# A change to a kernel

A Trainium2 kernel in raw Bass. Each change is traced through the code before it is run; then its result is given, and at the end why.

## The inputs

The reference program's inputs, by name, type and shape:

~~~text
L0_attn_x: float32 [4, 512, 512]
L0_attn_Wq: float32 [512, 512]
L0_attn_bq: float32 [512]
L0_attn_Wk: float32 [512, 512]
L0_attn_bk: float32 [512]
L0_attn_Wv: float32 [512, 512]
L0_attn_bv: float32 [512]
L0_attn_Wo: float32 [512, 512]
L0_attn_bo: float32 [512]
L0_ffn_SU_ug: float32 [512]
L0_ffn_SU_dp: float32 [2048]
L0_ffn_Wscale_ug: float32 [4096]
L0_ffn_Wscale_dp: float32 [512]
L0_ffn_W_up: float32 [2048, 512]
L0_ffn_W_gate: float32 [2048, 512]
L0_ffn_W_down: float32 [512, 2048]
L0_c: float32 [4, 512]
L0_wmod: float32 [512, 3072]
~~~

## The kernel

This version passes the check below. Parts that the changes do not touch are left out, as marked.

~~~python
from contextlib import ExitStack
import numpy as np
import concourse.bass as bass
from concourse import mybir
F32 = mybir.dt.float32
F32R = mybir.dt.float32r
ALU = mybir.AluOpType
ACT = mybir.ActivationFunctionType
AX = mybir.AxisListType
P = 128
B = 4
T = 512
H = 512
NT = T // P
KB = H // P
NH = 16
HS = H // NH
HG = P // HS
G = NH // HG
U = HG * NT
# ... lines 21 to 42 left out
def hadamard(n):
    h = np.ones((1, 1), np.float32)
    while h.shape[0] < n:
        h = np.block([[h, h], [h, -h]])
    return h.astype(np.float32)
def build_program(nc, a, stop=4):
    ctx = ExitStack()
    def sem(name):
        return ctx.enter_context(nc.semaphore(name))
    def dram(name, shape):
        return nc.dram_tensor(name, shape, F32, kind="Internal").ap()
    with ctx:
        out_gate_d = dram("out_gate_d", (B, H))
        attn_d = dram("attn_d", (B, G, P, T))
        ga_d = dram("ga_d", (B, 2 * H))
        x1_d = dram("x1_d", (B, NT, P, H))
        wd_d = dram("wd_d", (KB, P, INTER))
        def keep(name, shape, dt=F32):
            return ctx.enter_context(nc.sbuf_tensor(name, shape, dt))
        ident = keep("ident", [P, P])
        had = keep("had", [P, P], F32R)
        cols = keep("cols", [P, R_N])
        modc = keep("modc", [P, 4, KB, B])
        ffn_scale = keep("ffn_scale", [P, 2, IB])
        neg_half = keep("neg_half", [P, NT])
        bank = [ctx.enter_context(nc.psum_tensor(f"bank{i}", [P, 512], F32)) for i in range(8)]
        pair_w = [keep(f"pair_w_{part}", [P, KB, H], F32R) for part in ("hi", "lo")]
        pair_x = [keep(f"pair_x_{part}", [P, KB, T], F32R) for part in ("hi", "lo")]
        mod_acc_at = nc.sbuf_base
        mod_acc = keep("mod_acc", [P, H])
        tile_a = keep("tile_a", [P, 4, H])
        tile_b = keep("tile_b", [P, 4, H])
        arena_at = nc.sbuf_base
        arena = keep("arena", [P, 4 * NT, H])
# ... lines 77 to 83 stand in the diff
        if stop >= 3:
            h2_hi = keep("h2_hi", [P, KB, B * T], F32R)
            h2_lo = keep("h2_lo", [P, KB, B * T], F32R)
            raw_ug = keep("raw_ug", [P, 2, EB, H])
            raw_dn = keep("raw_dn", [P, KB, EB * P])
            wd_t_hi = keep("wd_t_hi", [P, H], F32R)
            tensors = dict(
                ident=ident, had=had, cols=cols, modc=modc, neg_half=neg_half, attn_d=attn_d, mod_acc=mod_acc,
                out_gate_d=out_gate_d, x1_d=x1_d, wd_d=wd_d, ffn_scale=ffn_scale, h2_hi=h2_hi, h2_lo=h2_lo,
# ... lines 93 to 105 stand in the diff
            return ctx.enter_context(nc.sbuf_tensor(name, shape, dt))
        w_hi, w_lo = ([t["pair_w"][part]] + [sb(f"w{n}_{name}", [P, KB, H], F32R) for n in "kv"]
                      for part, name in enumerate(("hi", "lo")))
        rope = [sb(f"rope_{n}", [P, T]) for n in ("cos", "sin")]
        xt = t["tile_a"]
        stats = sb("stats", [P, NT, 6])
        mean_var = sb("mean_var", [P, NT, 2])
        var_eps = sb("var_eps", [P, NT])
        rstd = sb("rstd", [P, NT])
        ht_f = sb("ht_f", [P, 2, T])
        ht = (t["pair_x"], t["pair_o"])
        qk_raw = sb("qk_raw", [P, 2, T])
        qk_swap = sb("qk_swap", [P, 2, T])
        qk_rot = sb("qk_rot", [P, 2, 2, T])
        bv_wide = sb("bv_wide", [P, H])
        v_sb = t["arena"][:, 2 * NT:4 * NT, :].rearrange("p (i t) n -> p i t n", i=2)
        probs = sb("probs", [P, HG, T])
        probs_t = [sb(f"probs_t{pair}", [P, HG, 2 * (pair + 1), 2 * P]) for pair in range(2)]
        neg_max = sb("neg_max", [P, 2, U])
        row_sum = sb("row_sum", [P, 2, U])
        row_inv = sb("row_inv", [P, U])
        inv_wide = sb("inv_wide", [P, NT, HG, HS])
        inv_t = sb("inv_t", [P, T])
        attn_out = sb("attn_out", [P, 2, T])
        rows = sb("rows", [P, P])
        had_raw = sb("had_raw", [P, P])
        silu_c = sb("silu_c", [P, KB, HS])
        mod_w = t["tile_b"]
        wdn = sb("wdn", [P, 2, INTER])
        wo_raw = mod_w
        gab = t["gab"]
        out_scale = gab[:, 2, :]
        ot_parts = ((w_hi[2], w_lo[2]), (w_hi[1], w_lo[1]), t["pair_o"], t["pair_w"])
        ot_raw = [t["tile_a"][:]] + [wdn[:, i, :].rearrange("p (k n) -> p k n", k=KB) for i in range(2)]
        wo_hi, wo_lo = t["pair_x"]
        mod_w01 = wdn[:].rearrange("p i (k n) -> p (i k) n", n=2 * H)
        s_bank, turn_bank, pr, vo = bank[0:HG], bank[HG:HG + 2], bank[6], bank[7]
        names = ("w_loaded0 w_loaded1 w_loaded2 head_loaded0 head_loaded1 tables_loaded w_split_hi w_split_lo v_split head_hi head_lo x_loaded stats_done aggr_done "
                 "vareps_done rstd_done normed pr_done qk_free v_free bv_loaded turned turn_free ht_hi_done ht_split swapped "
                 "sin_done cos_done rotated sc_done neg_max_done "
                 "exp_done masked av_done vo_free inv_done wide_done attn_stored0 attn_stored1 "
                 "ot_loaded0 ot_loaded1 ot_loaded2 ot_hi_done0 ot_hi_done1 ot_hi_done2 ot_hi_done3 "
                 "ot_split0 ot_split1 ot_split2 ot_split3 x0_loaded x1_loaded x2_loaded x_ready gab_loaded "
                 "o_free o_added x1_stored0 wo_loaded wo_hi_done wo_split out_scale_loaded gate_chain gates_ready "
                 "gates_stored ident_loaded rows_loaded scale_rows_loaded mod_loaded had_loaded cols_psum cols_done silu_done c_zero "
                 "mod_psum mod_rows modc_psum modc_done bias_scaled scale_done mod_added "
# ... lines 152 to 158 stand in the diff
                 raw_b[:, 1, :].rearrange("p (k n) -> p k n", k=KB))
        w_rest = (slice(P, H), slice(P, H), slice(0, H))
        x_by_batch = a["L0_attn_x"].rearrange("b (t p) h -> b p t h", p=P)
        GA, GB = slice(0, B), slice(3 * HS, 3 * HS + B)
        gate, gate_size = ht_f[:, 0, :], ht_f[:, 1, :]
        wd_rows = a["L0_ffn_W_down"].rearrange("(k p) n -> k p n", p=P)
        mod_rows_by_block = a["L0_wmod"].rearrange("(k p) (i n) -> k p i n", p=P, n=H)[:, :, 2:6, :]
        M = B * G
        NORM_AT = {(0, 1): (1, 0), (0, 2): (1, 1), (0, 3): (1, 2), (1, 0): (1, 3)}
        for nb in range(2, B):
            m0 = (nb - 1) * G
            NORM_AT.update({(m0 - 1, 2): (nb, 0), (m0 - 1, 3): (nb, 1), (m0, 0): (nb, 2), (m0, 2): (nb, 3)})
        MOD_AT = {(1, 3): 0, (2, 3): 1, (5, 3): 2, (6, 3): 3}
        def projections(m, q):
            if m == 0:
                return ((("k", 1, 0, 12), ("v", 0, 0, 12)), (("v", 1, 0, 12), ("v", 2, 0, 12)),
                        (("v", 3, 0, 12),), (("q", 2, 0, 12),))[q]
            if m == M - 1:
                return (("o", 3, 0, 9), ("o", 3, 9, 12), ("o", 4, 0, 12), ("o", 5, 0, 12))[q],
            last = {M - 3: (("q", M - 1), ("o", 0)), M - 2: (("o", 1), ("o", 2))}.get(m, (("v", m + 3), ("q", m + 2)))
            return (("k", m + 1, 0, 9), ("k", m + 1, 9, 12), last[0] + (0, 12), last[1] + (0, 12))[q],
        FLY_LEVELS, FLY_PIECES = 4, 4
        FLIES = FLY_LEVELS * FLY_PIECES
        FLY_AT = {}
        for k in range(KB):
            rounds = [(3 * k + i, q) for i in range(3) for q in range(NT) if (0, 2) <= (i, q) <= (2, 2)]
            for at in rounds:
                done = sum(len(pieces) for block, pieces in FLY_AT.values() if block == k)
# ... lines 187 to 191 left out
        PROJECTED = {use: i + 1 for i, use in enumerate(
# ... lines 193 to 199 left out
        def turn_uses():
            yield from (("norm", 0, kb) for kb in range(KB))
            for m in range(M):
                b, g = divmod(m, G)
                for q in range(NT):
                    u0 = m * U + q * HG
# ... lines 206 to 218 left out
            yield from (("probs", M * U - 2), ("probs", M * U - 1), ("inv", M - 1))
# ... lines 220 to 227 left out
        @block.sync
        def _(sp):
# ... lines 230 to 249 left out
            def load_ot(b):
                for i in range(2):
                    sp.wait_ge(s[f"attn_stored{i}"], 16 * (b + 1) * G // 2)
                sp.dma_start(ot_raw[b], t["attn_d"][b].rearrange("g p t -> p g t")).then_inc(s[f"ot_loaded{b}"], 16)
            def load_gates(b):
                sp.dma_start(gab[:, 2 * (b % 2):2 * (b % 2) + 2, :].rearrange("p i n -> p (i n)"),
                             t["ga_d"][b].partition_broadcast(P)).then_inc(s["gab_loaded"], 16)
# ... lines 257 to 265 left out
            for m in range(M):
                b, g = divmod(m, G)
# ... lines 268 to 275 left out
                if m == G:
# ... lines 277 to 297 left out
                if m == 13:
                    sp.wait_ge(s["ot_split0"], KB)
                    sp.dma_start(x_home(t, 2), x_by_batch[2]).then_inc(s["x2_loaded"], 16)
# ... lines 301 to 309 left out
            sp.wait_ge(s["o_added"], NT)
            sp.dma_start(t["x1_d"][0].rearrange("t p h -> p t h"), x_home(t, 0)).then_inc(s["x1_stored0"], 16)
            sp.wait_ge(s["x_ready"], NT)
            load_gates(2)
            sp.wait_ge(s["x1_stored0"], 16)
            sp.wait_ge(s["x2_loaded"], 16)
            sp.wait_ge(s["gab_loaded"], 16 * 3)
            sp.wait_ge(s["had_loaded"], 16)
        @block.tensor
        def _(pe):
            def project(kind, m, lo, hi):
                w, b = "qkvo".index(kind), m // G
                cs = slice(m % G * P, (m % G + 1) * P)
# ... lines 323 to 327 left out
                if lo == 0:
# ... lines 329 to 334 left out
                    elif (kind, m) == ("k", M - 1):
                        pe.wait_ge(s["o_free"], 1)
                    elif kind == "o" and m < 2:
                        pe.wait_ge(s["qk_free"], qk_freed("qk"[m], M - 1))
                    elif kind == "o" and m < 6:
                        pe.wait_ge(s["o_free"], m)
                    elif kind == "o":
                        pe.wait_ge(s["exp_done"], M * U)
# ... lines 343 to 360 left out
                for i in range(lo, hi):
# ... lines 362 to 364 left out
                    if kind == "v" and m and m % G == 0 and i % 3 == 0:
# ... lines 366 to 370 left out
                if hi == len(passes):
                    ins.then_inc(s["pr_done"], 1)
# ... lines 373 to 395 left out
            def scores(m, q):
                if m or q:
                    pe.wait_ge(s["exp_done"], m * U + q * HG)
# ... lines 399 to 405 left out
            def sums(m, pair):
# ... lines 407 to 409 left out
                pe.wait_ge(s["v_free"], (m // G + 1) * NT)
                pe.wait_ge(s["masked"], m * U + 2 * (pair + 1) * HG)
                for j in range(end + 1):
                    skip = P if j == end else 0
                    for h in range(HG):
                        hs = slice(h * HS, (h + 1) * HS)
                        ins = nc.tensor.matmul(vo[hs, 2 * pair * P + skip:2 * (pair + 1) * P], v_sb[:, m // G % 2, j, m % G * P + h * HS:m % G * P + (h + 1) * HS],
                                               probs_t[pair][:, h, j, skip:2 * P], start=j == 0, stop=j == end)
                ins.then_inc(s["av_done"], 1)
            def probs_transposes(uu):
                pe.wait_ge(s["exp_done"], uu + 1)
                out = turn_into("probs", uu)
                for j in range(uu % U // HG + 1):
# ... lines 423 to 450 left out
            for m in range(M):
                b, g = divmod(m, G)
                for q in range(NT):
                    u0 = m * U + q * HG
# ... lines 455 to 484 left out
            probs_transposes(M * U - 2)
            probs_transposes(M * U - 1)
# ... lines 487 to 491 left out
        @block.scalar
        def _(act):
# ... lines 494 to 524 left out
            def evac_qk(m, which):
                act.wait_ge(s["pr_done"], PROJECTED["qk"[which], m])
                if m:
                    act.wait_ge(s["rotated"], 2 * (m - 1) + which + 1)
                col = (R_BQ, R_BK)[which] + m % G
# ... lines 530 to 541 left out
            def evac_probs(uu):
                m, u = divmod(uu, U)
# ... lines 544 to 557 left out
            def exponent(uu):
                m, u = divmod(uu, U)
# ... lines 560 to 576 left out
            for m in range(M):
                b, g = divmod(m, G)
                for q in range(NT):
                    u0 = m * U + q * HG
# ... lines 581 to 603 left out
            for h in range(HG):
                evac_probs(M * U - HG + h)
            act.wait_ge(s["pr_done"], PROJECTED["k", M - 1])
            act.wait_ge(s["ot_loaded2"], 16)
            for kb in range(KB):
                if kb == 1:
                    evac_inv(M - 1)
                nc.scalar.activation(ot_parts[2][0][:, kb, :], ot_raw[2][:, kb, :], ACT.Copy).then_inc(s["ot_hi_done2"], 1)
        @block.vector
        def _(dve):
# ... lines 614 to 638 left out
            def split_norm(b, kb):
                if b >= 2 and kb == 0:
                    dve.wait_ge(s["pr_done"], PROJECTED["k", (b - 1) * G - 1])
# ... lines 642 to 657 left out
            def add_v_bias(n):
                dve.wait_ge(s["pr_done"], PROJECTED["v", n])
# ... lines 660 to 663 left out
            def inverse(m):
                dve.wait_ge(s["exp_done"], (m + 1) * U)
# ... lines 666 to 705 left out
            def split_wo_hi(kb):
                if kb == 0:
                    dve.wait_ge(s["wo_loaded"], 16)
                    dve.wait_ge(s["pr_done"], PROJECTED["k", 3 * G - 1])
                nc.vector.tensor_copy(wo_hi[:, kb, :], wo_raw[:, kb, :]).then_inc(s["wo_hi_done"], 1)
            def split_ot_hi(b, kb):
                if kb == 0:
                    dve.wait_ge(s["pr_done"], PROJECTED[("v", "k", "k", "q")[b], M - 1])
                    if b < B - 1:
                        dve.wait_ge(s[f"ot_loaded{b}"], 16)
                if b == B - 1:
                    dve.wait_ge(s["vo_free"], b * G + kb + 1)
                raw = ot_raw[b][:, kb, :] if b < B - 1 else attn_out[:, kb % 2, :]
                nc.vector.tensor_copy(ot_parts[b][0][:, kb, :], raw).then_inc(s[f"ot_hi_done{b}"], 1)
            def gate_output(i):
                dve.wait_ge(s["pr_done"], PROJECTED["o", i])
                if i == 0:
                    dve.wait_ge(s["gab_loaded"], 16 * 2)
                if i >= 2:
                    dve.wait_ge(s["o_added"], i - 1)
                out = s_bank[i - 6] if i >= 6 else pr
                nc.vector.tensor_tensor(ht_f[:, i % 2, :], out[:], gab[:, 2 * (i // NT), :], ALU.mult).then_inc(s["o_free"], 1)
            def add_output(i):
                dve.wait_ge(s["o_free"], i + 1)
                dve.wait_ge(s["x_ready"], i + 1)
                x = x_home(t, i // NT)[:, i % NT, :]
                nc.vector.tensor_tensor(x, x, ht_f[:, i % 2, :], ALU.add).then_inc(s["o_added"], 1)
# ... lines 733 to 776 left out
            for m in range(M):
                b, g = divmod(m, G)
                ahead = b < B - 1
                for q in range(NT):
                    u0 = m * U + q * HG
# ... lines 782 to 797 left out
                    if q == 1:
# ... lines 799 to 808 left out
                        if m == G + 1:
# ... lines 810 to 888 left out
        @block.gpsimd
        def _(pool):
# ... lines 891 to 918 left out
            def add_bias(i):
                pool.wait_ge(s[f"x{i // NT}_loaded"], 16)
                if i == 0:
                    pool.wait_ge(s["gab_loaded"], 16 * 2)
                x = x_home(t, i // NT)[:, i % NT, :]
                nc.gpsimd.tensor_tensor(x, x, gab[:, 2 * (i // NT) + 1, :], ALU.add).then_inc(s["x_ready"], 1)
            def mask(uu):
                u = uu % U
# ... lines 927 to 929 left out
                nc.gpsimd.affine_select(out=v, in_=v, compare_op=ALU.is_ge, fill=0.0, base=0,
                                        pattern=[[1, P]], channel_multiplier=-1).then_inc(s["masked"], 1)
# ... lines 932 to 955 left out
            for m in range(M):
                b, g = divmod(m, G)
                for q in range(NT):
                    u0 = m * U + q * HG
                    if (m, q) == (0, 1):
                        power(1)
                    if b < B - 2 and (g, q) == (2, 2):
                        power(b + 2)
                    if u0:
                        mask(u0 - 4)
                        mask(u0 - 3)
                    if m < M - 1:
                        (rope_cos, rope_add)[q % 2](m + 1, q // 2)
                    if u0:
                        mask(u0 - 2)
                        mask(u0 - 1)
                    if (m, q) in FLY_AT:
                        k, pieces = FLY_AT[m, q]
                        for i in pieces:
                            fly(k, i)
                    for kb in POOL_WO.get((m, q), ()):
                        split_wo_lo(kb)
                    for of, kb in POOL_OT.get((m, q), ()):
                        split_ot_lo(of, kb)
                    for i in POOL_X.get((m, q), ()):
                        add_bias(i)
            for h in range(HG):
                mask(M * U - HG + h)
            split_ot_lo(3, 2)
            for kb in range(KB):
                split_ot_lo(2, kb)
def weight_step(nc, t, wd_t, j, out):
    if j < 2 * EB:
        which, ib = divmod(j, EB)
        for kb in range(KB):
            ins = nc.tensor.transpose(out[:, kb * P:(kb + 1) * P], t["raw_ug"][:, which, ib, kb * P:(kb + 1) * P],
                                      t["ident"][:])
    elif j % 2 == 0:
        ib = j // 2 - EB
        for ht in range(KB):
            ins = nc.tensor.transpose(out[:, ht * P:(ht + 1) * P], t["raw_dn"][:, ht, ib * P:(ib + 1) * P], t["ident"][:])
    else:
        for i, part in enumerate(wd_t):
            ins = nc.tensor.matmul(out[:], t["had"][:], part, start=i == 0, stop=i == 1)
    return ins
def weight_parts(wd_t, slot, j):
    if j < 2 * EB:
        which, ib = divmod(j, EB)
        return [w[:, which, :, ib * P:(ib + 1) * P] for w in slot[0:2]]
    if j % 2 == 0:
        return wd_t
    return [w[:, j // 2 - EB, :] for w in slot[2:4]]
def weight_source(j, out):
    return out[:].rearrange("p (k n) -> p k n", k=KB) if j < 2 * EB else out[:]
def slice_rows(a, t):
# ... lines 1011 to 1017 stand in the diff
            return ctx.enter_context(nc.sbuf_tensor(name, shape, dt))
        wo_hi, wo_lo = t["pair_x"]
        ot_parts = {2: t["pair_o"], 3: t["pair_w"]}
        wd_t = [t["wd_t_hi"][:], nc.alloc_sbuf_tensor_at("wd_t_lo", [P, H], F32R, offset=t["mod_acc_at"])[:]]
        gab = t["gab"]
        act_f = sb("act_f", [P, 2, T])
        gated = act_f
        z_at = nc.sbuf_base
        z_even = sb("z", [P, KB, T])[:]
        wdn1 = [nc.alloc_sbuf_tensor_at(f"wdn1_{part}", [P, EB, H], F32R, offset=z_at + i * EB * H * 4)
                for i, part in enumerate(("hi", "lo"))]
        table = sb("table", [P, NT])
        stats = sb("stats2", [P, NT, 6])
        mean_var = sb("mean_var2", [P, B, NT, 2])
        var_eps = sb("var_eps2", [P, B, NT])
        rstd = sb("rstd2", [P, B, NT])
        shift = sb("shift2", [P, B, NT])
        z = (z_even, t["arena"][:, 0:NT, :]) * 2
        z2 = (t["tile_b"][:], t["arena"][:, NT:2 * NT, :], t["tile_a"][:], t["arena"][:, NT:2 * NT, :])
        ACC_AT = (2, 3, 1, 0)
        def acc(b, tt):
            return t["arena"][:, ACC_AT[b] * NT + tt, :]
        def acc_of(b):
            return t["arena"][:, ACC_AT[b] * NT:(ACC_AT[b] + 1) * NT, :]
        slots = [t["slot0"], [w[:].rearrange("p a n -> p (a n)").rearrange("p (w k n) -> p w k n", w=2, k=KB)
                              for w in t["pair_w"]] + wdn1]
        act_hi, act_lo = (x[:].rearrange("p (a i) t -> p a i t", a=2) for x in t["pair_x"])
        out_gate, last_y = (gab[:, 2 * i:2 * i + 2, :] for i in range(2))
        turned = t["tile_b"][:, 0:2, :]
        x1 = (t["tile_a"], t["tile_b"])
        o_bank, t_bank = bank[0:2], bank[6:8]
        h_bank = bank[4:8]
        modc_bank = bank[2:4]
        prep0_bank = bank[2:4] * 2 + bank[0:2] * 2
        g_bank, u_bank, prep_bank = bank[0:2], bank[2:4], bank[7]
        def y_place(i):
            n = i - B * NT
            if n < 0:
                return bank[4 + i % 2], i - 2
            return bank[4 + n % 3], i - 3 if n > 2 else (i - 2, i - 2, -1)[n]
        names = ("x3_loaded gab_loaded x_ready o_psum o_free o_added "
                 "stats_done aggr_done vareps_done rstd_done shift_done normed tr_psum tr_free "
                 "x1_stored1 x1_stored2 x1_stored3 fly1 fly2 h_psum hi_done h_free "
                 "modc_psum modc_chain ug0_loaded dn0_loaded prep0_psum prep0_hi prep0_lo "
                 "ug_loaded dn_loaded turned prep_psum prep_hi prep_lo g_psum u_psum silu_done "
# ... lines 1063 to 1069 stand in the diff
        fs = t["ffn_scale"]
        x_by_batch = a["L0_attn_x"].rearrange("b (t p) h -> b p t h", p=P)
        x1_by_batch = t["x1_d"].rearrange("b t p h -> b p t h")
        out_by_batch = a["out"].rearrange("b (t p) h -> b p t h", p=P)
        up_blocks, gate_blocks = (a[n].rearrange("(e j i) (k a c) -> e a i k j c", e=NE, i=SQ, k=KB, a=QD)
                                  for n in ("L0_ffn_W_up", "L0_ffn_W_gate"))
        down_blocks = t["wd_d"].rearrange("k (f i) (e g a c) -> e a g i k f c", i=SQ, e=NE, g=EB, a=QD)
        raw_ug = t["raw_ug"][:].rearrange("p w i n -> p w (i n)").rearrange("p w (k j c) -> p w k j c", k=KB, c=SQ)
        raw_dn = t["raw_dn"][:].rearrange("p k n -> p (k n)").rearrange("p (g k f c) -> p g k f c", g=EB, k=KB, c=SQ)
        JB = P // SQ
        def o_tile(i):
            return (i // NT - 2) * NT + i % NT
        def turn_source(j):
            if j < 2 * EB:
                which, ib = divmod(j, EB)
                return raw_ug[:, which, :, ib * JB:(ib + 1) * JB, :]
            return raw_dn[:, j // 2 - EB, :, :, :]
        def turn_number(e, j):
            return (e - 1) * 3 * EB + (j if j < 2 * EB else EB + j // 2)
        def is_turned(j):
            return j < 2 * EB or j % 2 == 0
        def step_source(e, j):
            if not is_turned(j):
                return prep_bank[:]
            out = turned[:, turn_number(e, j) % 2, :]
            return out.rearrange("p (k n) -> p k n", k=KB) if j < 2 * EB else out
        def steps_at(e, j):
            if e == LAST:
                return ()
            return ((), (), (0,), (1,), (2,), (3, 4), (5, 6), (7,))[j] if e == 0 else (j,)
        def order():
            for e in range(NE):
                for j in range(BE):
                    downs = []
                    if e == 0:
                        downs = {4: [0], 5: [1], 6: [2]}.get(j, [])
                    elif j % EB == 0:
                        downs.append(e * B + j // EB - 1)
                    if e == LAST and j == BE - EB:
                        downs = []
                    if e == LAST and j == BE - 1:
                        downs.append(NE * B - 2)
                    yield e, j, downs
        @block.sync
        def _(sp):
            up_rows, gate_rows, down_cols = slice_rows(a, t)
            sp.dma_start(gab[:, 2:4, :].rearrange("p i n -> p (i n)"), t["ga_d"][3].partition_broadcast(P)).then_inc(
                s["gab_loaded"], 16)
            sp.dma_start(t["x1_d"][1].rearrange("t p h -> p t h"), x_home(t, 1)).then_inc(s["x1_stored1"], 16)
            sp.dma_start(x_home(t, 3), x_by_batch[3]).then_inc(s["x3_loaded"], 16)
            sp.dma_start(t["raw_ug"][:, 0, :, :], up_rows[0]).then_inc(s["ug0_loaded"], 16)
            sp.dma_start(t["raw_ug"][:, 1, :, :], gate_rows[0]).then_inc(s["ug0_loaded"], 16)
            sp.dma_start(t["raw_dn"][:], down_cols[0]).then_inc(s["dn0_loaded"], 16)
            def load(e):
                for which, blocks in enumerate((up_blocks, gate_blocks)):
                    for q in range(QD):
                        sp.dma_start(raw_ug[q * SQ:(q + 1) * SQ, which, :, :, :], blocks[e, q]).then_inc(s["ug_loaded"], 16)
            def load_down(e):
                for q in range(QD):
                    for g in range(EB):
                        sp.dma_start(raw_dn[q * SQ:(q + 1) * SQ, g, :, :, :], down_blocks[e, q, g]).then_inc(s["dn_loaded"], 16)
            for i in range(2 * NT, 4 * NT):
                b, tt = divmod(i, NT)
                if i == 14:
                    sp.wait_ge(s["prep0_psum"], 2 * EB)
                    load(1)
                sp.wait_ge(s["o_added"], o_tile(i) + 1)
                sp.dma_start(t["x1_d"][b, tt], x_home(t, b)[:, tt, :]).then_inc(s[f"x1_stored{b}"], 16)
            for b in range(2):
                sp.dma_start(out_gate[:, b, :], t["out_gate_d"][b].partition_broadcast(P)).then_inc(s[f"og_loaded{b}"], 16)
            for b in (2, 3):
                sp.wait_ge(s[f"x1_stored{b}"], 16 * NT)
# ... lines 1142 to 1145 left out
            for e in range(2, NE):
                sp.wait_ge(s["turned"], turn_number(e - 1, 2 * EB - 1) + 1)
                load(e)
                sp.wait_ge(s["turned"], turn_number(e, 0))
                load_down(e)
            sp.wait_ge(s["prep_lo"], LAST * WEIGHT_STEPS)
            sp.dma_start(x1[1][:], x1_by_batch[1]).then_inc(s["x1_loaded1"], 16)
            for b in range(1, B):
                sp.wait_ge(s["acc_based"], b * NT)
                if b + 1 < B:
                    sp.dma_start(x1[(b + 1) % 2][:], x1_by_batch[b + 1]).then_inc(s[f"x1_loaded{(b + 1) % 2}"], 16)
                sp.wait_ge(s["out_done"], b * NT)
                sp.dma_start(out_by_batch[b - 1], acc_of(b - 1)).then_inc(s["out_stored"], 16)
                if b + 1 < B:
                    sp.dma_start(out_gate[:, (b + 1) % 2, :], t["out_gate_d"][b + 1].partition_broadcast(P)).then_inc(
                        s[f"og_loaded{(b + 1) % 2}"], 16)
            for tt in range(NT):
                sp.wait_ge(s["out_done"], (B - 1) * NT + tt + 1)
                sp.dma_start(out_by_batch[B - 1][:, tt, :], acc(B - 1, tt)).then_inc(s["out_stored"], 16)
            sp.wait_ge(s["out_stored"], 16 * (B - 1 + NT))
        @block.tensor
        def _(pe):
            def output(i):
                b, tt = divmod(i, NT)
                hi, lo = ot_parts[b]
                ts = slice(tt * P, (tt + 1) * P)
                n = o_tile(i)
                if n >= 2:
                    pe.wait_ge(s["o_free"], n - 1)
                for kb in range(KB):
                    for part, (ot_, wo_) in enumerate(((hi, wo_hi), (lo, wo_hi), (hi, wo_lo))):
                        ins = nc.tensor.matmul(o_bank[n % 2][:], ot_[:, kb, ts], wo_[:, kb, :],
                                               start=kb == 0 and part == 0, stop=kb == KB - 1 and part == 2)
                ins.then_inc(s["o_psum"], 1)
            def transposes(b):
                for kb in range(KB):
                    n = b * KB + kb
                    if n >= 2:
                        pe.wait_ge(s["tr_free"], n - 1)
                    if b in (1, 2) and kb < 2:
                        pe.wait_ge(s["h_free"], (b - 1) * KB + 2 + kb + 1)
                    for tt in range(NT):
                        if kb == 0:
                            pe.wait_ge(s["normed"], b * NT + tt + 1)
                        ins = nc.tensor.transpose(t_bank[n % 2][:, tt * P:(tt + 1) * P],
                                                  x_home(t, b)[:, tt, kb * P:(kb + 1) * P], t["ident"][:])
                    ins.then_inc(s["tr_psum"], 1)
            def hadamard_128(b):
                for kb in range(KB):
                    pe.wait_ge(s["fly2"], 2 * b + kb // 2 + 1)
                    if b:
                        pe.wait_ge(s["h_free"], (b - 1) * KB + kb + 1)
                    if b == 2 and kb >= 2:
                        pe.wait_ge(s["tr_free"], 3 * KB + kb + 1)
                    nc.tensor.matmul(h_bank[kb][:], t["had"][:].bitcast(F32), z[b][:, kb, :], start=True,
                                     stop=True).then_inc(s["h_psum"], 1)
# ... lines 1202 to 1215 left out
            def up_gate(e, j):
# ... lines 1217 to 1221 left out
                if e == 0 and j < EB:
                    pe.wait_ge(s["o_free"], 2 * NT - 1 + j)
# ... lines 1224 to 1278 left out
                    pe.wait_ge(s["prep_lo"], (e - 1) * WEIGHT_STEPS + 2 * EB)
                up_gate(e, j)
                if e == 0 and j < 2 * EB:
                    weights((2 * EB + j,))
                if (e, j) == (0, 0):
                    hadamard_128(1)
                if (e, j) == (0, 1):
                    transposes(2)
                if (e, j) == (0, 2):
                    transposes(3)
                    hadamard_128(2)
                if (e, j) == (0, 3):
                    hadamard_128(3)
                for step in steps_at(e, j):
                    prep(e + 1, step)
                for n_ in downs:
                    down(n_)
            down(NE * B - 1)
        @block.scalar
        def _(act):
            def weights(steps):
                for j in steps:
                    act.wait_ge(s["prep0_psum"], j + 1)
                    nc.scalar.activation(weight_parts(wd_t, t["slot0"], j)[0], weight_source(j, prep0_bank[j]),
                                         ACT.Copy).then_inc(s["prep0_hi"], 1)
            def normalize(b):
                act.wait_ge(s["shift_done"], b + 1)
                if b:
                    act.wait_ge(s[f"x1_stored{b}"], 16 if b == 1 else 16 * NT)
                for tt in range(NT):
                    x = x_home(t, b)[:, tt, :]
                    nc.scalar.activation(x, x, ACT.Identity, bias=shift[:, b, tt:tt + 1],
                                         scale=rstd[:, b, tt:tt + 1]).then_inc(s["normed"], 1)
            def evacuate(b):
                if b == 0:
                    act.wait_ge(s["modc_chain"], 4)
                if b >= 2:
                    act.wait_ge(s["h_psum"], (b - 1) * KB)
                for kb in range(KB):
                    n = b * KB + kb
                    act.wait_ge(s["tr_psum"], n + 1)
                    nc.scalar.activation(z[b][:, kb, :], t_bank[n % 2][:], ACT.Identity,
                                         bias=t["modc"][:, 2, kb, b:b + 1],
                                         scale=t["modc"][:, 3, kb, b:b + 1]).then_inc(s["tr_free"], 1)
            def transform_hi(b):
                for kb in range(KB):
                    act.wait_ge(s["h_psum"], b * KB + kb + 1)
                    nc.scalar.activation(t["h2_hi"][:, kb, b * T:(b + 1) * T], h_bank[kb][:],
                                         ACT.Copy).then_inc(s["hi_done"], 1)
            normalize(0)
            evacuate(0)
            weights(range(EB))
            normalize(1)
            transform_hi(0)
# ... lines 1333 to 1335 left out
            for e, j, _ in order():
                i = e * BE + j
                ib = j % EB
                if (e, j) == (0, 0):
                    act.wait_ge(s["o_added"], 2 * NT)
                wait_apart(act, s["act_passed"], (s["g_psum"], i + 1), (s["act_split"], i + 1))
                nc.scalar.activation(act_f[:, ib % 2, :], g_bank[ib % 2][:], ACT.Silu,
                                     scale=fs[:, 1, e * EB + ib:e * EB + ib + 1]).then_inc(s["silu_done"], 1)
                if (e, j) == (0, 0):
                    normalize(2)
                if e == 0 and j < 2 * EB:
                    weights((2 * EB + j,))
                if (e, j) == (0, 0):
                    transform_hi(1)
                if (e, j) == (0, 1):
                    evacuate(2)
                    normalize(3)
                if (e, j) == (0, 2):
                    evacuate(3)
                    transform_hi(2)
                if (e, j) == (0, 3):
                    transform_hi(3)
                for step in steps_at(e, j):
                    if is_turned(step):
                        act.wait_ge(s["turned"], turn_number(e + 1, step) + 1)
                    else:
                        act.wait_ge(s["prep_psum"], e * EB + step // 2 - EB + 1)
                    nc.scalar.activation(weight_parts(wd_t, slots[(e + 1) % 2], step)[0], step_source(e + 1, step),
                                         ACT.Copy).then_inc(s["prep_hi"], 1)
        @block.vector
        def _(dve):
            def gate_output(i):
                n = o_tile(i)
                dve.wait_ge(s["o_psum"], n + 1)
                if i == 12:
                    dve.wait_ge(s["gab_loaded"], 16)
                if n >= 2:
                    dve.wait_ge(s["o_added"], n - 1)
                nc.vector.tensor_tensor(gated[:, n % 2, :], o_bank[n % 2][:], gab[:, 2 * (i // NT - 2), :],
                                        ALU.mult).then_inc(s["o_free"], 1)
            def add_output(i):
                n = o_tile(i)
                dve.wait_ge(s["o_free"], n + 1)
                dve.wait_ge(s["x_ready"], n + 1)
                x = x_home(t, i // NT)[:, i % NT, :]
                nc.vector.tensor_tensor(x, x, gated[:, n % 2, :], ALU.add).then_inc(s["o_added"], 1)
            def row_stats(b, tt):
                if b >= 2:
                    dve.wait_ge(s["o_added"], o_tile(b * NT + tt) + 1)
                nc.vector.bn_stats(stats[:, tt, :], x_home(t, b)[:, tt, :]).then_inc(s["stats_done"], 1)
            def aggregate(b):
                dve.wait_ge(s["stats_done"], (b + 1) * NT)
                for tt in range(NT):
                    nc.vector.bn_aggr(mean_var[:, b, tt, :], stats[:, tt, :]).then_inc(s["aggr_done"], 1)
                dve.wait_ge(s["aggr_done"], (b + 1) * NT)
                nc.vector.tensor_scalar(var_eps[:, b, :], mean_var[:, b, :, 1], EPS, None, ALU.add).then_inc(s["vareps_done"], 1)
            def shift_of(b):
                dve.wait_ge(s["rstd_done"], b + 1)
                nc.vector.scalar_tensor_tensor(out=shift[:, b, :], in0=mean_var[:, b, :, 0], scalar=-1.0, in1=rstd[:, b, :],
                                               op0=ALU.mult, op1=ALU.mult).then_inc(s["shift_done"], 1)
# ... lines 1396 to 1415 left out
            def weights(steps):
                for j in steps:
                    dve.wait_ge(s["prep0_hi"], j + 1)
                    hi, lo = weight_parts(wd_t, t["slot0"], j)
# ... lines 1420 to 1475 left out
                    dve.wait_ge(s["acc_done"], i + 1)
                    dve.wait_ge(s["acc_based"], n + 1)
                    nc.vector.tensor_tensor(acc(b, tt), last_y[:, tt % 2, :], acc(b, tt), ALU.add).then_inc(s["out_done"], 1)
            def close(n_):
                if n_ < LAST * B:
                    accumulate(n_)
                else:
                    finish(n_ - LAST * B)
            def turn(e, j):
                if j == 0:
                    dve.wait_ge(s["ug_loaded"], 16 * 2 * QD * e)
                if j == 2 * EB:
                    dve.wait_ge(s["dn_loaded"], 16 * QD * EB * e)
                n = turn_number(e, j)
                if n >= 2:
                    dve.wait_ge(s["prep_lo"], prep_number(n - 2) + 1)
                nc.vector.transpose(turned[:, n % 2, :], turn_source(j)).then_inc(s["turned"], 1)
            def prep_number(n):
                e, i = divmod(n, 3 * EB)
                return e * WEIGHT_STEPS + (i if i < 2 * EB else 2 * (i - EB))
            def evict_output(i):
                gate_output(i)
                add_output(i)
            def row_statistics(b):
                for tt in range(NT):
                    row_stats(b, tt)
                aggregate(b)
            modulation()
            row_statistics(0)
            evict_output(8)
            shift_of(0)
            evict_output(9)
            row_statistics(1)
            evict_output(10)
            shift_of(1)
            butterfly(0)
            evict_output(11)
            weights(range(EB))
            evict_output(12)
            transform_lo(0)
            weights(range(EB, 2 * EB))
            evict_output(13)
            evict_output(14)
            butterfly(1)
            evict_output(15)
            row_statistics(2)
            shift_of(2)
            for e, j, downs in order():
                for step in steps_at(e, j):
                    if is_turned(step):
                        turn(e + 1, step)
                if (e, j) == (0, 4):
                    close(0)
# ... lines 1529 to 1539 left out
                    butterfly(3)
                if (e, j) == (0, 3):
                    transform_lo(3)
                for n_ in downs:
                    if n_:
                        close(n_)
                for step in steps_at(e, j):
                    dve.wait_ge(s["prep_hi"], e * WEIGHT_STEPS + step + 1)
                    hi, lo = weight_parts(wd_t, slots[(e + 1) % 2], step)
                    nc.vector.tensor_tensor(lo, step_source(e + 1, step), hi.bitcast(F32),
                                            ALU.subtract).then_inc(s["prep_lo"], 1)
                if (e, j) >= (LAST - 1, BE - 1) and (e, j) != (LAST, BE - 1):
                    b, ib = divmod((j + 1) % BE, EB)
                    for tt in range(ib * NT // EB, (ib + 1) * NT // EB):
                        base(b, tt)
            close(NE * B - 1)
        @block.gpsimd
        def _(pool):
            def add_bias(i):
                if i == 12:
                    pool.wait_ge(s["x3_loaded"], 16)
                    pool.wait_ge(s["gab_loaded"], 16)
                x = x_home(t, i // NT)[:, i % NT, :]
                nc.gpsimd.tensor_tensor(x, x, gab[:, 2 * (i // NT - 2) + 1, :], ALU.add).then_inc(s["x_ready"], 1)
            def power(b):
                pool.wait_ge(s["vareps_done"], b + 1)
                nc.gpsimd.tensor_tensor(rstd[:, b, :], var_eps[:, b, :], t["neg_half"][:], ALU.pow).then_inc(s["rstd_done"], 1)
            for i in range(8, 11):
                add_bias(i)
            power(0)
            add_bias(11)
            power(1)
            for i in range(12, 16):
                add_bias(i)
            power(2)
            power(3)
_CONSTANTS = {
    "ident": np.eye(P, dtype=np.float32),
    "had": hadamard(P),
    "cos": rope_tables()[0],
    "sin": rope_tables()[1],
}
def kernel(**inputs):
    import concourse.bacc as _bacc
    from concourse.bass_utils import run_bass_kernel_spmd as _run
    nc = _bacc.Bacc("TRN2", target_bir_lowering=False, num_devices=1)
    arrays, aps = {}, {}
    for name, value in [*inputs.items(), *_CONSTANTS.items()]:
        value = np.ascontiguousarray(value)
        arrays[f"in_{name}"] = value
        aps[name] = nc.dram_tensor(f"in_{name}", value.shape, mybir.dt.from_np(value.dtype), kind="ExternalInput").ap()
    aps["out"] = nc.dram_tensor("out_0", (B, T, H), F32, kind="ExternalOutput").ap()
    build_program(nc, aps)
    return _run(nc, [arrays], core_ids=[0]).results[0]["out_0"]
~~~

## The check

Each version is built for the chip and then run in the instruction-level simulator with its race detector on. The run must end, and the outputs must be finite and agree with the reference within bounds. A version can fail by a data race, a semaphore race, a deadlock, NaN or inf, wrong values, a read of memory that it has not written, or a refusal by the build. The simulator fills memory that was never written with NaN and refuses most reads of bytes that still belong to an earlier tile.

## Change 1, to the kernel above

~~~diff
--- before.py
+++ after.py
@@ -77,7 +77,8 @@
         pair_o = [nc.alloc_sbuf_tensor_at(f"pair_o_{part}", [P, KB, T], F32R, offset=arena_at + i * KB * T * 4)
                   for i, part in enumerate(("hi", "lo"))]
         gab = keep("gab", [P, 4, H])
-        stage_attention(nc, a, sem, bank, dict(
+        block = ctx.enter_context(nc.Block())
+        stage_attention(nc, block, a, sem, bank, dict(
             ident=ident, had=had, cols=cols, modc=modc, ffn_scale=ffn_scale, neg_half=neg_half,
             mod_acc=mod_acc, attn_d=attn_d, wd_d=wd_d, out_gate_d=out_gate_d, tile_a=tile_a, tile_b=tile_b,
             pair_w=pair_w, pair_x=pair_x, arena=arena, pair_o=pair_o, gab=gab, ga_d=ga_d, x1_d=x1_d))
@@ -93,13 +94,13 @@
                 tile_a=tile_a, tile_b=tile_b, pair_w=pair_w, pair_x=pair_x, raw_ug=raw_ug, raw_dn=raw_dn,
                 arena=arena, pair_o=pair_o, gab=gab, ga_d=ga_d,
                 mod_acc_at=mod_acc_at, wd_t_hi=wd_t_hi, slot0=slice_tiles(keep))
-            stage_tail(nc, a, sem, bank, tensors)
+            stage_tail(nc, block, a, sem, bank, tensors)
 def x_home(t, b):
     return (t["tile_b"][:], t["arena"][:, 2 * NT:3 * NT, :], t["tile_a"][:], t["arena"][:, 3 * NT:4 * NT, :])[b]
 def slice_tiles(alloc):
     return [alloc(f"w{kind}0_{part}", shape, F32R)
             for kind, shape in (("ug", [P, 2, KB, EB * P]), ("dn", [P, EB, H])) for part in ("hi", "lo")]
-def stage_attention(nc, a, sem, bank, t):
+def stage_attention(nc, block, a, sem, bank, t):
     ctx = ExitStack()
     with ctx:
         def sb(name, shape, dt=F32):
@@ -152,7 +153,6 @@
                  "wd_loaded wd_stored butterfly act_passed dve_passed pool_passed")
         s = {n: sem("b_" + n) for n in names.split()}
         mod01_loaded = [sem(f"b_mod01_loaded{kb}") for kb in range(KB)]
-        block = ctx.enter_context(nc.Block())
         swap_pairs = [j ^ 1 for j in range(32)]
         raw_b = probs_t[1][:].rearrange("p (i h) j n -> p i (h j n)", i=2)
         w_raw = (probs[:], raw_b[:, 0, :].rearrange("p (k n) -> p k n", k=KB),
@@ -1011,7 +1011,7 @@
     return (a["L0_ffn_W_up"].rearrange("(e i p) h -> e p i h", i=EB, p=P),
             a["L0_ffn_W_gate"].rearrange("(e i p) h -> e p i h", i=EB, p=P),
             t["wd_d"].rearrange("k p (e n) -> e p k n", n=EB * P))
-def stage_tail(nc, a, sem, bank, t):
+def stage_tail(nc, block, a, sem, bank, t):
     ctx = ExitStack()
     with ctx:
         def sb(name, shape, dt=F32):
@@ -1063,7 +1063,6 @@
                  "act_done act_hi_done act_split y_psum acc_done og_loaded0 og_loaded1 x1_loaded0 x1_loaded1 "
                  "acc_gated acc_based out_done out_stored act_passed")
         s = {n: sem("c_" + n) for n in names.split()}
-        block = ctx.enter_context(nc.Block())
         SB, CB = (slice(n * HS, n * HS + B) for n in (1, 2))
         BE = B * EB
         LAST = NE - 1
~~~

### Trace

1. Hunks in order.
   - Hunk 1 enters one `nc.Block()` in `build_program`, after `gab`, and passes it to `stage_attention`.
   - Hunk 2 passes the same block to `stage_tail` and changes `stage_attention`'s signature.
   - Hunk 3 removes the block entered in `stage_attention`'s own `ctx`.
   - Hunk 4 changes `stage_tail`'s signature.
   - Hunk 5 removes the block entered in `stage_tail`'s `ctx`.
   - No buffer, bank, semaphore count or index is edited. What changes is the boundary between the stages.

2. Names. `block` exists before both calls, and both stages receive it in the same position. Semaphores come from `sem`, which enters the outer `ctx`, with prefixes `b_` and `c_`, so the stages share no semaphore. No stale count can satisfy a tail wait. This closes at `s = {n: sem("c_" + n) for n in names.split()}`.

3. What ordered the stages before? Block 1 was left at the end of `with ctx:` in `stage_attention`, before any tail instruction. Now the only block closes after the tail, so each engine's attention body is followed by its tail body inside one block. The printed code adds no barrier or wait between them. The Trainium skill's overview says engines have separate instruction streams and synchronize only through semaphores. Every handover from one engine to another therefore has to be covered by a semaphore wait, directly or through other engines, or by a barrier.

4. Pool, first tail trip. Is `add_bias(8)` ordered after the loads it reads?
   - It computes i // NT = 2, so x is `x_home(t, 2)[:, 0, :]`, which is `tile_a`, and the bias is `gab[:, 1, :]`.
   - `tile_a` is written by `sp.dma_start(x_home(t, 2), x_by_batch[2]).then_inc(s["x2_loaded"], 16)`.
   - `gab[:, 0:2]` is written by `load_gates(2)`, the third increment of `b_gab_loaded`.
   - The printed waits for both are `sp.wait_ge(s["x2_loaded"], 16)` and `sp.wait_ge(s["gab_loaded"], 16 * 3)`, on the sync queue only.
   - In the tail, `add_bias` waits only under `if i == 12`, on `c_` semaphores. For i = 8, 9, 10 there is no wait.
   - Pool's attention body ends with `split_ot_lo(2, kb)`, whose body is left out, but that concerns `pair_o`. The printed attention `add_bias` waits for only `16 * 2` of `gab_loaded`.
   - On the printed lines, the DMA write of `gab[:, 1, :]` and Pool's read have no edge. The suspicion stands: a race.

5. Sync, first tail trips. Could the tail's loads overtake attention's consumers?
   - Sync leaves attention after `o_added` ≥ 4, `x_ready` ≥ 4 and the DMA counts.
   - Its next DMA writes `gab[:, 2:4, :]` from `ga_d[3]`.
   - Attention's `gate_output(i)` for i = 4..7 reads `gab[:, 2, :]`, and `add_bias(4..7)` reads `gab[:, 3, :]`.
   - `o_added` ≥ 4 covers only i = 0..3; the last trip, i = 7, would need 8. The DMA may overwrite gates still to be read.
   - The following DMA stores `x_home(t, 1)` to `x1_d[1]`, again with no wait for outputs 4..7, while `add_output(4..7)` updates those bytes. Another race.

6. TensorE. Tail `output(8)` has n = 0, so `if n >= 2` skips its wait.
   - It writes `o_bank[0]` = `bank[0]` and reads `ot_parts[2]` = `pair_o`.
   - Attention's `gate_output(6)` reads `s_bank[0]`, also `bank[0]`, on VectorE, and no printed tail wait on TensorE covers that read.
   - ScalarE writes the high part of `pair_o` in attention's last loop, with `ot_hi_done2`; Pool writes the low part in `split_ot_lo(2, kb)`. `output` waits for neither.
   - The head of the tail's tensor loop is left out, so a wait there cannot be excluded, but `b_` counts are not in the tail's `s`.

7. SBUF reuse. `sb` buffers are released at the end of `stage_attention`, and `raw_ug`, `h2_hi` and others are allocated afterwards. Sync then issues `raw_ug` loads with no wait. Which attention buffers lie beneath is not formed here. The hazard is of the same kind and adds nothing to the verdict.

8. Could it stop instead? The tail's waits are on counts its own bodies raise, and attention's waits are unchanged. No cycle appears. The second registration on each engine of one block depends on the builder, which no printed line decides.

9. Ranking. The surest fault is the missing edge between sync's `gab`/`tile_a` loads and Pool's `add_bias(8)`, together with sync overwriting `gab[:, 2:4]` before outputs 4..7. These conflicts are unordered on every schedule, whatever values result. Wrong values would be a later effect. The forecast is a data race reported by the detector.

Verdict before the run: it fails with a data race (chance of passing: 4 in 100).

### Result

The version failed with a data race.

~~~text
RaceCondition: Single-core race (core 0)
WRITE(gab) without proper synchronization with prior op READ(gab) which is Pool instruction #417, but this WRITE is only synchronized with Pool instructions through #397. The current op is SDMA packets on HWDGE queue of SP (qSPDynamicHW) engines 0,1,2,3,4,5,6,7,8,9,10,11,12,13,14,15 (#55 on engine 0).
Prior Instruction I-6772 :  PL TensorTensor wait:S[b_x1_loaded]>=16 out=[dt.float32@arena_set+5632:[[8192, 128], [1, 512]]] in=[dt.float32@arena_set+5632:[[8192, 128], [1, 512]], dt.float32@gab_set+1536:[[2048, 128], [1, 512]]] op=AluOpType.add  update:S[b_x_ready]++1
Current Instruction I-6800 :  SP DMACopy out=[dt.float32@gab_set+1024:[[2048, 128], [1, 1024]]] in=[dt.float32@ga_d_set+3072:[[0, 128], [1, 1024]]] queue=qSPDynamicHW mode=Copy oob_is_err=True cce_op=AluOpType.bypass single_packet=False ant_dge_precooked=True  update:S[c_gab_loaded]+=16
~~~

## Why change 1 failed

Another version passed the same check. Against the failing version (the hunks that bear on the fault; 3 others are left out):

~~~diff
--- before.py
+++ after.py
@@ -78,7 +78,7 @@
                   for i, part in enumerate(("hi", "lo"))]
         gab = keep("gab", [P, 4, H])
         block = ctx.enter_context(nc.Block())
-        stage_attention(nc, block, a, sem, bank, dict(
+        attention, last_projection = stage_attention(nc, block, a, sem, bank, dict(
             ident=ident, had=had, cols=cols, modc=modc, ffn_scale=ffn_scale, neg_half=neg_half,
             mod_acc=mod_acc, attn_d=attn_d, wd_d=wd_d, out_gate_d=out_gate_d, tile_a=tile_a, tile_b=tile_b,
             pair_w=pair_w, pair_x=pair_x, arena=arena, pair_o=pair_o, gab=gab, ga_d=ga_d, x1_d=x1_d))
@@ -93,7 +93,8 @@
                 out_gate_d=out_gate_d, x1_d=x1_d, wd_d=wd_d, ffn_scale=ffn_scale, h2_hi=h2_hi, h2_lo=h2_lo,
                 tile_a=tile_a, tile_b=tile_b, pair_w=pair_w, pair_x=pair_x, raw_ug=raw_ug, raw_dn=raw_dn,
                 arena=arena, pair_o=pair_o, gab=gab, ga_d=ga_d,
-                mod_acc_at=mod_acc_at, wd_t_hi=wd_t_hi, slot0=slice_tiles(keep))
+                mod_acc_at=mod_acc_at, wd_t_hi=wd_t_hi, slot0=slice_tiles(keep), attention=attention,
+                last_projection=last_projection)
             stage_tail(nc, block, a, sem, bank, tensors)
 def x_home(t, b):
     return (t["tile_b"][:], t["arena"][:, 2 * NT:3 * NT, :], t["tile_a"][:], t["arena"][:, 3 * NT:4 * NT, :])[b]
@@ -984,6 +985,7 @@
             split_ot_lo(3, 2)
             for kb in range(KB):
                 split_ot_lo(2, kb)
+    return s, PROJECTED["o", 7]
 def weight_step(nc, t, wd_t, j, out):
     if j < 2 * EB:
         which, ib = divmod(j, EB)
@@ -1045,6 +1047,7 @@
         out_gate, last_y = (gab[:, 2 * i:2 * i + 2, :] for i in range(2))
         turned = t["tile_b"][:, 0:2, :]
         x1 = (t["tile_a"], t["tile_b"])
+        attention = t["attention"]
         o_bank, t_bank = bank[0:2], bank[6:8]
         h_bank = bank[4:8]
         modc_bank = bank[2:4]
@@ -1112,6 +1115,12 @@
         @block.sync
         def _(sp):
             up_rows, gate_rows, down_cols = slice_rows(a, t)
+            sp.wait_ge(attention["o_added"], 2 * NT)
+            sp.wait_ge(attention["x_ready"], 2 * NT)
+            sp.wait_ge(attention["pr_done"], t["last_projection"])
+            sp.wait_ge(attention["ot_hi_done2"], KB)
+            sp.wait_ge(attention["ot_split2"], KB)
+            sp.wait_ge(attention["masked"], B * G * U)
             sp.dma_start(gab[:, 2:4, :].rearrange("p i n -> p (i n)"), t["ga_d"][3].partition_broadcast(P)).then_inc(
                 s["gab_loaded"], 16)
             sp.dma_start(t["x1_d"][1].rearrange("t p h -> p t h"), x_home(t, 1)).then_inc(s["x1_stored1"], 16)
@@ -1169,8 +1178,12 @@
                 hi, lo = ot_parts[b]
                 ts = slice(tt * P, (tt + 1) * P)
                 n = o_tile(i)
+                if n == 0:
+                    pe.wait_ge(attention["ot_split2"], KB)
                 if n >= 2:
                     pe.wait_ge(s["o_free"], n - 1)
+                else:
+                    pe.wait_ge(attention["o_free"], 2 * NT - 1 + n)
                 for kb in range(KB):
                     for part, (ot_, wo_) in enumerate(((hi, wo_hi), (lo, wo_hi), (hi, wo_lo))):
                         ins = nc.tensor.matmul(o_bank[n % 2][:], ot_[:, kb, ts], wo_[:, kb, :],
@@ -1563,6 +1582,8 @@
             def power(b):
                 pool.wait_ge(s["vareps_done"], b + 1)
                 nc.gpsimd.tensor_tensor(rstd[:, b, :], var_eps[:, b, :], t["neg_half"][:], ALU.pow).then_inc(s["rstd_done"], 1)
+            pool.wait_ge(attention["x2_loaded"], 16)
+            pool.wait_ge(attention["gab_loaded"], 16 * 3)
             for i in range(8, 11):
                 add_bias(i)
             power(0)
~~~

The message's DMA writes `gab` from element 1024, 1024 long. That is `gab[:, 2:4, :]`, the tail's first sync load, from `ga_d[3]`. Pool #417 reads `gab` at 1536, which is `gab[:, 3, :]`, and arena slot 5632/512 = 11. That is attention's `add_bias(7)`, as `b_x_ready` confirms.

Sync leaves attention after `sp.wait_ge(s["x_ready"], NT)`, which covers the adds for batch 0 only, while `add_bias(7)` makes the eighth increment. In the original, attention's own `nc.Block()` closed before the tail's began, and that boundary stood in for the wait. This is inferred: no printed line or page spells out what a block's exit does.

The repair hands attention's semaphores to the tail and makes sync wait for `attention["x_ready"]` and `attention["o_added"]` at `2 * NT` = 8. The first orders Pool's read before the DMA, the second VectorE's reads of `gab[:, 2, :]`. This cures the fault.

The deciding rule is the Trainium skill's overview: engines run in parallel and synchronize only through semaphores. A chip is exposed too, since the load may replace the bias before `add_bias(7)` reads it; whether it would in a given run is not run.

The trace in hindsight. The forecast was right. Step 5 decided it: it names the DMA over `gab[:, 2:4, :]`, the reads by `add_bias(4..7)`, and the shortfall of 4 against 8. Step 9 puts `add_bias(8)` beside it; the message reports only step 5's pair.

Step 4's missing edges are gone in the passing version, where Pool waits for `attention["x2_loaded"]` and `attention["gab_loaded"]` at 48. Step 6's are gone too: TensorE waits for `attention["ot_split2"]`, and for `attention["o_free"]` at 7 and then 8. Step 6 left open the unprinted head of the tensor loop, and step 7 left its overlap unformed. The result settles step 8's doubt: the shared block built, and the run reached the tail's first load.

To carry over. When two stages are merged into one block, list for each engine's first tail instructions, sync's DMAs above all, every earlier access to the same bytes. Check that the wait count reaches the last such access, here 8 rather than 4.
